# A change to a kernel

A Trainium2 kernel in Tile for eight cores. Each change is traced through the code before it is run; then its result is given, and at the end why.

## The inputs

From the reference program:

~~~python
kernel_name = 'mk_conv_preact_d1_conv_nchw512_d28a3c'
_drawn_inputs = setup_float32
def setup_float32(seed: int = 0):
    np.random.seed(seed)
    _w = jnp.asarray
    def _rec_inputs():
        import jax
        import jax.numpy as jnp
        _gk = jax.random.key(0)
        x = -0.0002928 + 1 * jax.random.normal(jax.random.fold_in(_gk, 1), (4, 512, 64, 32), jnp.float32)
        return x
    x = _rec_inputs()
    def _L0_conv_setup():
        import jax, jax.numpy as jnp
        import numpy as np
        HEADS = 8
        EPS = 1e-05
        def _layernorm(x, gamma, beta):
            mu = jnp.mean(x, axis=-1, keepdims=True)
            var = jnp.var(x, axis=-1, keepdims=True)
            return (x - mu) * jax.lax.rsqrt(var + EPS) * gamma + beta
        key = jax.random.key(0)
        ks = jax.random.split(key, 4)
        dim = 512
        x = jax.random.normal(ks[0], (4, dim, 64, 32), dtype=jnp.float32)
        w_qkv = jax.random.normal(ks[1], (dim, 3 * dim), dtype=jnp.float32) * dim ** (-0.5)
        b_qkv = jnp.zeros((3 * dim,), jnp.float32)
        w_out = jax.random.normal(ks[2], (dim, dim), dtype=jnp.float32) * dim ** (-0.5)
        b_out = jnp.zeros((dim,), jnp.float32)
        gamma1 = jnp.ones((dim,), jnp.float32)
        beta1 = jnp.zeros((dim,), jnp.float32)
        gamma2 = jnp.ones((dim,), jnp.float32)
        beta2 = jnp.zeros((dim,), jnp.float32)
        return {'x': x, 'w_qkv': w_qkv, 'b_qkv': b_qkv, 'w_out': w_out, 'b_out': b_out, 'gamma1': gamma1, 'beta1': beta1, 'gamma2': gamma2, 'beta2': beta2}
    _L0_conv_all = _L0_conv_setup()
    _L0_conv_in = {k: v for k, v in _L0_conv_all.items() if k in ('w_qkv', 'b_qkv', 'w_out', 'b_out', 'gamma1', 'beta1', 'gamma2', 'beta2', )}
    del _L0_conv_all
    return {
        "x": x,
        "L0_conv_w_qkv": _L0_conv_in["w_qkv"],
        "L0_conv_b_qkv": _L0_conv_in["b_qkv"],
        "L0_conv_w_out": _L0_conv_in["w_out"],
        "L0_conv_b_out": _L0_conv_in["b_out"],
        "L0_conv_gamma1": _L0_conv_in["gamma1"],
        "L0_conv_beta1": _L0_conv_in["beta1"],
        "L0_conv_gamma2": _L0_conv_in["gamma2"],
        "L0_conv_beta2": _L0_conv_in["beta2"],
    }
def setup_float32(seed=0):
    import zlib
    import numpy as np
    out = dict(_drawn_inputs(seed))
    spreads = {'L0_conv_b_qkv': (0.0, 0.1),
     'L0_conv_b_out': (0.0, 0.1),
     'L0_conv_gamma1': (1.0, 0.2),
     'L0_conv_beta1': (0.0, 0.1),
     'L0_conv_gamma2': (1.0, 0.2),
     'L0_conv_beta2': (0.0, 0.1)}
    factors = {}
    for name, (base, spread) in spreads.items():
        noise = np.random.default_rng([zlib.crc32(name.encode()), seed]).standard_normal(out[name].shape)
        drawn = base * np.exp(spread * noise) if base else spread * noise
        out[name] = jnp.asarray(drawn.astype(out[name].dtype))
    for name, factor in factors.items():
        out[name] = (out[name] * factor).astype(out[name].dtype)
    return out
def setup_inputs():
    return {k: jnp.asarray(v).astype(jnp.bfloat16) for k, v in setup_float32(0).items()}
~~~

## The kernel

This version passes the check below.

~~~python
import ml_dtypes
import numpy as np
from concourse import bass, mybir
from concourse.replica_groups import get_cc_xor_peer_info
F32 = mybir.dt.float32
BF16 = mybir.dt.bfloat16
ACT = mybir.ActivationFunctionType
OP = mybir.AluOpType
ENG = mybir.EngineType
C = 512
CT = 4
TOK = 1024
DH = 64
NP = 4
KT = 8
NL = 4
LW = TOK // NL
CHUNKS = [(0, 256), (256, 256), (512, 256), (768, 128), (896, 128)]
NC_ = len(CHUNKS)
GROUPS = [list(range(8))]
SCALE = DH ** -0.5
def input_shard_spec():
    return {"x": (("core_a", "core_b"), None, "hbm", None)}
def kernel(tc, ins, outs):
    nc = tc.nc
    out = outs[0]
    x_d = ins["x"][0].rearrange("c f t -> c (f t)")
    out_d = out.rearrange("b (t p) f w -> b p t (f w)", p=128)
    with (
        tc.tile_pool(name="const", bufs=1) as cp,
        tc.tile_pool(name="work", bufs=2) as wp,
        tc.tile_pool(name="pt", bufs=12) as ptp,
        tc.tile_pool(name="sc", bufs=3, space=bass.MemoryType.PSUM) as scp,
        tc.tile_pool(name="acc", bufs=1, space=bass.MemoryType.PSUM) as accp,
        tc.tile_pool(name="tmp", bufs=1, space=bass.MemoryType.PSUM) as tmpp,
    ):
        x_sb = cp.tile([128, CT, TOK], BF16, name="x_sb")
        xh = cp.tile([128, CT, TOK], BF16, name="xh")
        res = x_sb
        wraw = cp.tile([128, CT, 3 * C], BF16, name="wraw")
        wg = cp.tile([128, CT, 3 * C], BF16, name="wg")
        woraw = cp.tile([128, CT, C], BF16, name="woraw")
        spare = wraw[:].rearrange("p t f -> p (t f)")
        wo = spare[:, 0:CT * C].rearrange("p (t f) -> p t f", t=CT)
        vecs = cp.tile([28, 128], BF16, name="vecs")
        vt = cp.tile([128, 28], F32, name="vt")
        vtb = cp.tile([128, 28], BF16, name="vtb")
        bvb = cp.tile([128, C], BF16, name="bvb")
        vbias = cp.tile([128, C], BF16, name="vbias")
        qb = cp.tile([128, NP], F32, name="qb")
        cvec = cp.tile([128, CT], F32, name="cvec")
        ident = cp.tile([128, 128], BF16, name="ident")
        ones = cp.tile([128, 512], BF16, name="ones")
        onec = cp.tile([128, 128], BF16, name="onec")
        gmat = cp.tile([128, 128], F32, name="gmat")
        eps = cp.tile([128, 1], F32, name="eps")
        stat = cp.tile([128, CT, 2], F32, name="stat")
        stat_r = cp.tile([128, CT, 2], F32, name="stat_r")
        ks = [[cp.tile([128, TOK], BF16, name=f"k{s}_{p}") for p in range(NP)] for s in "or"]
        vs = [[cp.tile([128, KT, 2, DH + 1], BF16, name=f"v{s}_{p}") for p in range(NP)] for s in "or"]
        qs = [cp.tile([128, TOK], BF16, name=f"q_{p}") for p in range(NP)]
        o_sb = [spare[:, 2048 + 4 * q0:2048 + 4 * (q0 + w)].rearrange("p (i f) -> p i f", f=C) for q0, w in CHUNKS]
        fin = [cp.tile([128, CT, w], BF16, name=f"fin{i}") for i, (_, w) in enumerate(CHUNKS)]
        allf = [cp.tile([128, 7, CT, w], BF16, name=f"allf{i}") for i, (_, w) in enumerate(CHUNKS)]
        shared = [stat_r[:]] + [t[:] for t in ks[1]] + [t[:] for t in vs[1]] + [t[:] for t in allf]
        nc.scalar.preload_act_table_set("natural_log_exp_and_others")
        with tc.collective(replica_groups=GROUPS, sems=2 + 2 * NP + 2 * NC_, shared_outs=shared) as cc:
            s_stat, s_k0b, *rest = cc.sems
            s_k, s_v, s_n, s_f = rest[:NP], rest[NP:2 * NP], rest[2 * NP:2 * NP + NC_], rest[2 * NP + NC_:]
            def to_sibling(dst, src, sem):
                n = 0
                for arm in tc.SwitchCoreId([ENG.Pool], n=128):
                    peer = get_cc_xor_peer_info(arm.logical, 1)
                    n = peer.peer_dma_mask.bit_count()
                    cc.remote_dma(dst, src, remote_sem=sem, pid=peer.peer_pid,
                                  routing_id=peer.peer_routing_id, dma_engine_mask=peer.peer_dma_mask)
                cc.wait_inc(sem, n, acquire=[dst])
            def to_rank0(ci):
                q0, w = CHUNKS[ci]
                for arm in tc.SwitchCoreId([ENG.Pool, ENG.SP], n=128):
                    r = arm.logical % 8
                    base = arm.logical - r
                    if r:
                        peer = get_cc_xor_peer_info(arm.logical, r)
                        cc.remote_dma(allf[ci][:, r - 1], fin[ci][:], remote_sem=(s_n if r < 4 else s_f)[ci], pid=peer.peer_pid,
                                      routing_id=peer.peer_routing_id, dma_engine_mask=peer.peer_dma_mask)
                    else:
                        nc.sync.dma_start(out=out_d[0, :, :, q0:q0 + w], in_=fin[ci][:])
                        for sem, rs in ((s_n[ci], range(1, 4)), (s_f[ci], range(4, 8))):
                            n = sum(get_cc_xor_peer_info(base + i, i).peer_dma_mask.bit_count() for i in rs)
                            cc.wait_inc(sem, n, acquire=[allf[ci][:, rs[0] - 1:rs[-1]]])
                            for i in rs:
                                off = TOK * (i % 2) + q0
                                nc.sync.dma_start(out=out_d[i // 2, :, :, off:off + w], in_=allf[ci][:, i - 1])
            for eng, t in ((nc.sync, 0), (nc.scalar, 1), (nc.sync, 3), (nc.scalar, 2)):
                eng.dma_start(out=x_sb[:, t, :], in_=x_d[128 * t:128 * (t + 1), :])
            wq_d = ins["L0_conv_w_qkv"].rearrange("(t p) f -> p t f", p=128)
            for eng, i, n in ((nc.sync, 0, "gamma1"), (nc.sync, 1, "beta1"), (nc.scalar, 2, "gamma2"), (nc.scalar, 3, "beta2"),
                              (nc.scalar, 4, "b_out")):
                eng.dma_start(out=vecs[4 * i:4 * i + 4, :], in_=ins["L0_conv_" + n].rearrange("(t p) -> t p", p=128))
            nc.sync.dma_start(out=vecs[20:24, :], in_=ins["L0_conv_b_qkv"][0:C].rearrange("(t p) -> t p", p=128))
            for j in (1, 0):
                nc.sync.dma_start(out=wraw[:, :, C * j:C * (j + 1)], in_=wq_d[:, :, C * j:C * (j + 1)])
            grp = np.arange(128) // 16
            nc.gpsimd.dma_start(out=ident[:], in_=nc.inline_tensor(np.eye(128).astype(ml_dtypes.bfloat16), name="ident_c")[:])
            nc.gpsimd.dma_start(out=gmat[:], in_=nc.inline_tensor(((grp[:, None] == grp[None, :]) / 32.0).astype(np.float32), name="gmat_c")[:])
            nc.vector.memset(ones[:], 1.0)
            nc.vector.memset(onec[:], 1.0 / C)
            nc.vector.memset(eps[:], 1e-5)
            for p in range(NP):
                nc.vector.memset(vs[0][p][:, :, :, DH:DH + 1], 1.0)
            gam1, bet1, gam2, bet2, bo, bq = (vt[:, 4 * i:4 * i + 4] for i in range(6))
            bet1b, bet2b = vtb[:, 4:8], vtb[:, 12:16]
            def tmp_ps(shape=(128, 512), dt=F32):
                return tmpp.tile(list(shape), dt, name="tmp")
            def scale_w(j, p0, p1, eng, ts=range(CT)):
                for t in ts:
                    cs = slice(C * j + 128 * p0, C * j + 128 * p1)
                    if eng is nc.scalar:
                        nc.scalar.activation(wg[:, t, cs], wraw[:, t, cs], ACT.Copy, scale=gam1[:, t:t + 1])
                    else:
                        eng.tensor_scalar(wg[:, t, cs], wraw[:, t, cs], gam1[:, t:t + 1], None, OP.mult)
            def warm(n, mv=None):
                ps = accp.tile([128, 512], F32, name="acc")
                for _ in range(n):
                    nc.tensor.matmul(ps[:], ones[:, 0:128], ones[:] if mv is None else mv, start=True, stop=True)
            with tc.manual_schedule(engines={ENG.PE, ENG.Activation, ENG.DVE}):
                for t in range(3):
                    bs = wp.tile([128, 2, 6], F32, name="bs", bufs=3)
                    for j in range(2):
                        nc.vector.bn_stats(bs[:, j, :], x_sb[:, t, 512 * j:512 * (j + 1)])
                    nc.vector.bn_aggr(stat[:, t, :], bs[:])
                junk = xh[:, 0, :]
                nc.scalar.activation(junk, x_sb[:, 3, :], ACT.Copy, scale=1.0 / TOK, accum_out=stat[:, 3, 0:1])
                nc.scalar.activation(junk, x_sb[:, 3, :], ACT.Square, scale=1.0 / 32.0, accum_out=stat[:, 3, 1:2])
                msq = wp.tile([128, 3], F32, name="msq", bufs=1)
                nc.vector.tensor_tensor(msq[:], stat[:, 0:3, 0], stat[:, 0:3, 0], OP.mult)
                nc.vector.tensor_tensor(stat[:, 0:3, 1], stat[:, 0:3, 1], msq[:], OP.add)
                to_sibling(stat_r[:], stat[:], s_stat)
                for dst in (wraw[:, 0, 2 * C:2 * C + 1], bvb[:, 0:1], woraw[:, 0, 0:1]):
                    nc.vector.tensor_copy(dst, stat[:, 0, 0:1])
                nc.sync.dma_start(out=wraw[:, :, 2 * C:3 * C], in_=wq_d[:, :, 2 * C:3 * C])
                nc.sync.dma_start(out=bvb[:], in_=ins["L0_conv_b_qkv"][2 * C:3 * C].unsqueeze(0).partition_broadcast(128))
                nc.sync.dma_start(out=woraw[:], in_=ins["L0_conv_w_out"].rearrange("(t p) f -> p t f", p=128))
                def put_vecs(a, b):
                    pv = tmp_ps((128, 28), BF16)
                    nc.tensor.transpose(pv[:, 0:b], vecs[0:b, :], ident[0:b, 0:b])
                    nc.vector.tensor_copy(vtb[:, a:b], pv[:, a:b])
                    nc.vector.tensor_copy(vt[:, a:b], vtb[:, a:b])
                def prep_bias():
                    ps = tmp_ps((128, NP))
                    for m in range(NP):
                        for t in range(CT):
                            nc.tensor.matmul(ps[:, m:m + 1], wraw[:, t, 128 * m:128 * (m + 1)], bet1b[:, t:t + 1], start=t == 0, stop=t == CT - 1)
                    nc.vector.tensor_tensor(qb[:], ps[:], bq, OP.add)
                warm(8, x_sb[:, 3, 0:512])
                put_vecs(0, 24)
                warm(6)
                scale_w(1, 0, 1, nc.vector)
                scale_w(0, 0, 1, nc.vector)
                scale_w(2, 0, 1, nc.gpsimd)
                scale_w(1, 1, NP, nc.gpsimd)
                ssum = wp.tile([128, CT, 2], F32, name="ssum", bufs=1)
                nc.vector.tensor_tensor(ssum[:], stat[:], stat_r[:], OP.add)
                gp = tmp_ps((128, CT, 2))
                nc.tensor.matmul(gp[:].rearrange("p a b -> p (a b)"), gmat[:], ssum[:].rearrange("p a b -> p (a b)"), start=True, stop=True)
                gv = wp.tile([128, CT], F32, name="gv", bufs=1)
                ga = cp.tile([128, CT], F32, name="ga")
                gd = cp.tile([128, CT], F32, name="gd")
                nc.scalar.activation(gv[:], gp[:, :, 0], ACT.Square)
                nc.vector.tensor_tensor(gv[:], gp[:, :, 1], gv[:], OP.subtract)
                nc.scalar.activation(ga[:], gv[:], ACT.Ln, bias=eps[:])
                nc.scalar.activation(ga[:], ga[:], ACT.Exp, scale=-0.5)
                nc.vector.scalar_tensor_tensor(gd[:], gp[:, :, 0], -1.0, ga[:], OP.mult, OP.mult)
                ln = {}
                def ln_g(j):
                    cs = slice(LW * j, LW * (j + 1))
                    gt = wp.tile([128, CT, LW], BF16, name="gt")
                    g2 = wp.tile([128, CT, LW], BF16, name="g2")
                    for t in range(2):
                        nc.scalar.activation(g2[:, t, :], x_sb[:, t, cs], ACT.Square, scale=ga[:, t:t + 1], bias=gd[:, t:t + 1])
                    for t in (2, 3, 0, 1):
                        nc.vector.tensor_scalar(gt[:, t, :], x_sb[:, t, cs], ga[:, t:t + 1], gd[:, t:t + 1], OP.mult, OP.add)
                    nc.vector.tensor_tensor(g2[:, 2:4, :], gt[:, 2:4, :], gt[:, 2:4, :], OP.mult)
                    ln[j] = [gt, g2]
                def ln_sum(j):
                    gt, g2 = ln[j]
                    ps = scp.tile([128, 1024], F32, name="sc")
                    st = ps[:, 0:512].rearrange("p (a b) -> p a b", a=2)
                    for t in (2, 3, 0, 1):
                        nc.tensor.matmul(st[:, 0, :], onec[:], gt[:, t, :], start=t == 2, stop=t == 1)
                    for t in (0, 1, 2, 3):
                        nc.tensor.matmul(st[:, 1, :], onec[:], g2[:, t, :], start=t == 0, stop=t == 3)
                    mu = wp.tile([128, LW], BF16, name="mu")
                    m2 = wp.tile([128, LW], F32, name="m2")
                    nc.scalar.activation(m2[:], st[:, 0, :], ACT.Square)
                    nc.scalar.activation(mu[:], st[:, 0, :], ACT.Copy)
                    ln[j] = [gt, ps, st, mu, m2]
                def ln_var(j):
                    gt, ps, st, mu, m2 = ln[j]
                    nc.vector.tensor_tensor(st[:, 1, :], st[:, 1, :], m2[:], OP.subtract)
                def ln_xc(j):
                    gt, ps, st, mu, m2 = ln[j]
                    xc = wp.tile([128, CT, LW], BF16, name="xc")
                    nc.vector.tensor_tensor(xc[:], gt[:], mu[:].unsqueeze(1).to_broadcast([128, CT, LW]), OP.subtract)
                    ln[j] = [ps, st, xc]
                def ln_rstd(j):
                    ps, st, xc = ln[j]
                    rr = wp.tile([128, LW], BF16, name="rr")
                    nc.scalar.activation(st[:, 1, :], st[:, 1, :], ACT.Ln, bias=eps[:])
                    nc.scalar.activation(rr[:], st[:, 1, :], ACT.Exp, scale=-0.5)
                    ln[j] = [ps, xc, rr]
                def kq_mm(j):
                    ps, xc, rr = ln[j]
                    for i, off in ((2, 0), (3, C)):
                        for t in range(CT):
                            nc.tensor.matmul(ps[:, LW * i:LW * (i + 1)], wg[:, t, off:off + 128], xc[:, t, :], start=t == 0, stop=t == CT - 1)
                def kq_evac(j):
                    ps, xc, rr = ln.pop(j)
                    cs = slice(LW * j, LW * (j + 1))
                    nc.vector.tensor_tensor(qs[0][:, cs], ps[:, 512:512 + LW], rr[:], OP.mult)
                    nc.vector.tensor_tensor(ks[0][0][:, cs], ps[:, 512 + LW:1024], rr[:], OP.mult)
                    nc.vector.tensor_scalar(qs[0][:, cs], qs[0][:, cs], qb[:, 0:1], None, OP.add)
                    if j % 2 == 1:
                        h = slice(512 * (j // 2), 512 * (j // 2) + 512)
                        to_sibling(ks[1][0][:, h], ks[0][0][:, h], s_k[0] if j == 1 else s_k0b)
                    for t in range(CT):
                        nc.gpsimd.tensor_tensor(xh[:, t, cs], xc[:, t, :], rr[:], OP.mult)
                def k_piece(p, j):
                    cs = slice(LW * j, LW * (j + 1))
                    ps = tmp_ps((128, LW))
                    for t in range(CT):
                        nc.tensor.matmul(ps[:], wg[:, t, C + 128 * p:C + 128 * (p + 1)], xh[:, t, cs], start=t == 0, stop=t == CT - 1)
                    nc.vector.tensor_copy(ks[0][p][:, cs], ps[:])
                    if j == NL - 1:
                        to_sibling(ks[1][p][:], ks[0][p][:], s_k[p])
                def q_piece(p, j):
                    cs = slice(LW * j, LW * (j + 1))
                    ps = tmp_ps((128, LW))
                    for t in range(CT):
                        nc.tensor.matmul(ps[:], wg[:, t, 128 * p:128 * (p + 1)], xh[:, t, cs], start=t == 0, stop=t == CT - 1)
                    nc.vector.tensor_scalar(qs[p][:, cs], ps[:], qb[:, p:p + 1], None, OP.add)
                def v_piece(p, j):
                    ps = tmp_ps((128, 2, 2, DH))
                    for i in range(2):
                        tt = 2 * j + i
                        for t in range(CT):
                            nc.tensor.matmul(ps[:, i].rearrange("p h d -> p (h d)"), xh[:, t, 128 * tt:128 * (tt + 1)],
                                             wg[:, t, 2 * C + 128 * p:2 * C + 128 * (p + 1)], start=t == 0, stop=t == CT - 1)
                    for i in range(2):
                        nc.vector.tensor_tensor(vs[0][p][:, 2 * j + i, :, 0:DH], ps[:, i],
                                                vbias[:, 128 * p:128 * (p + 1)].rearrange("p (h d) -> p h d", h=2), OP.add)
                    if j == NL - 1:
                        to_sibling(vs[1][p][:], vs[0][p][:], s_v[p])
                def nunits(c):
                    return 16 * CHUNKS[c][1] // 512
                accs = {}
                pts = {}
                def tiles_of(c, u):
                    n = 512 // CHUNKS[c][1]
                    s, k0 = divmod(n * u, KT)
                    return s, range(k0, k0 + n)
                def qk(n):
                    c, p, u = n
                    q0, w = CHUNKS[c]
                    s, kts = tiles_of(c, u)
                    ps = scp.tile([128, 1024], F32, name="sc")
                    for i, kt in enumerate(kts):
                        for hh in range(2):
                            rows = slice(64 * hh, 64 * hh + 64)
                            nc.tensor.matmul(ps[:, 512 * hh + w * i:512 * hh + w * (i + 1)], ks[s][p][rows, 128 * kt:128 * (kt + 1)],
                                             qs[p][rows, q0:q0 + w], start=True, stop=True)
                    pt = ptp.tile([128, 2, 512], BF16, name="pt")
                    nc.scalar.activation(pt[:].rearrange("p h k -> p (h k)"), ps[:], ACT.Exp, scale=SCALE)
                    pts[n] = pt
                def pv_(n):
                    c, p, u = n
                    q0, w = CHUNKS[c]
                    nq = w // 128
                    s, kts = tiles_of(c, u)
                    last = nunits(c) - 1
                    if u == 0:
                        accs[c, p] = accp.tile([128, nq, 2, DH + 1], F32, name="acc")
                    acc, pt = accs[c, p], pts.pop(n)
                    for i, kt in enumerate(kts):
                        for hh in range(2):
                            for qt in range(nq):
                                nc.tensor.matmul(acc[:, qt, hh, :], pt[:, hh, w * i + 128 * qt:w * i + 128 * (qt + 1)],
                                                 vs[s][p][:, kt, hh, :], start=u == 0 and i == 0 and hh == 0 and qt == 0,
                                                 stop=u == last and i == len(kts) - 1, skip_group_check=True)
                    if u == last:
                        rz = wp.tile([128, nq, 2, 1], F32, name="rz")
                        nc.vector.reciprocal(rz[:], acc[:, :, :, DH:DH + 1])
                        nc.vector.tensor_tensor(
                            o_sb[c][:, :, 128 * p:128 * (p + 1)].rearrange("p q (h d) -> p q h d", h=2),
                            acc[:, :, :, 0:DH], rz[:].to_broadcast([128, nq, 2, DH]), OP.mult)
                def finish_chunk(c):
                    q0, w = CHUNKS[c]
                    nq = w // 128
                    osb = o_sb[c]
                    on = wp.tile([128, nq, C], BF16, name="on")
                    onT = wp.tile([128, CT, w], BF16, name="onT")
                    mv = wp.tile([128, nq, 2], F32, name="mv")
                    rs = wp.tile([128, nq], F32, name="rs")
                    def stats():
                        for i in range(nq):
                            bs = wp.tile([128, 6], F32, name="bs2", bufs=4)
                            nc.vector.bn_stats(bs[:], osb[:, i, :])
                            nc.vector.bn_aggr(mv[:, i, :], bs[:])
                    def norm():
                        nc.scalar.activation(rs[:], mv[:, :, 1], ACT.Ln, bias=eps[:])
                        nc.scalar.activation(rs[:], rs[:], ACT.Exp, scale=-0.5)
                        for i in range(nq):
                            nc.vector.tensor_scalar(on[:, i, :], osb[:, i, :], mv[:, i, 0:1], rs[:, i:i + 1], OP.subtract, OP.mult)
                    def tr():
                        tp = tmp_ps((128, CT, w), BF16)
                        for i in range(nq):
                            for t in range(CT):
                                nc.tensor.transpose(tp[:, t, 128 * i:128 * (i + 1)], on[:, i, 128 * t:128 * (t + 1)], ident[:])
                        nc.vector.tensor_copy(onT[:], tp[:])
                    def proj(ct0, n):
                        ps = tmp_ps((128, n, w))
                        for i in range(n):
                            for t in range(CT):
                                nc.tensor.matmul(ps[:, i, :], wo[:, t, 128 * (ct0 + i):128 * (ct0 + i + 1)], onT[:, t, :], start=t == 0, stop=t == CT - 1)
                        nc.vector.tensor_tensor(fin[c][:, ct0:ct0 + n, :], ps[:], res[:, ct0:ct0 + n, q0:q0 + w], OP.add)
                        if ct0 + n == CT:
                            to_rank0(c)
                    n = 1 if w == 256 else 2
                    return [stats, norm, tr] + [lambda ct=ct: proj(ct, n) for ct in range(0, CT, n)]
                def prep_wo():
                    for t in range(CT):
                        nc.vector.tensor_scalar(wo[:, t, :], woraw[:, t, :], gam2[:, t:t + 1], None, OP.mult)
                    ps = tmp_ps((128, CT))
                    for m in range(CT):
                        for t in range(CT):
                            nc.tensor.matmul(ps[:, m:m + 1], woraw[:, t, 128 * m:128 * (m + 1)], bet2b[:, t:t + 1], start=t == 0, stop=t == CT - 1)
                    nc.vector.tensor_tensor(cvec[:], ps[:], bo, OP.add)
                    nc.vector.tensor_tensor(cvec[:], cvec[:], bet1, OP.add)
                def prep_res(t):
                    xg = wp.tile([128, TOK], BF16, name="xg")
                    nc.vector.tensor_scalar(xg[:], xh[:, t, :], gam1[:, t:t + 1], cvec[:, t:t + 1], OP.mult, OP.add)
                    nc.vector.tensor_tensor(res[:, t, :], xg[:], x_sb[:, t, :], OP.add)
                def prep_vbias():
                    ps = tmp_ps()
                    for t in range(CT):
                        nc.tensor.matmul(ps[:], bet1b[:, t:t + 1].to_broadcast([128, 128]), wraw[:, t, 2 * C:3 * C], start=t == 0, stop=t == CT - 1)
                    nc.vector.tensor_tensor(vbias[:], ps[:], bvb[:], OP.add)
                ln_g(0)
                warm(6)
                ln_g(1)
                ln_sum(0)
                ln_var(0)
                ln_xc(0)
                ln_rstd(0)
                warm(2)
                ln_sum(1)
                prep_bias()
                kq_mm(0)
                ln_var(1)
                kq_evac(0)
                ln_xc(1)
                ln_rstd(1)
                warm(4)
                qk((0, 0, 0))
                ln_g(2)
                kq_mm(1)
                kq_evac(1)
                ln_sum(2)
                qk((0, 0, 1))
                ln_var(2)
                ln_xc(2)
                ln_rstd(2)
                prep_vbias()
                qk((1, 0, 0))
                ln_g(3)
                kq_mm(2)
                qk((1, 0, 1))
                kq_evac(2)
                ln_sum(3)
                v_piece(0, 0)
                qk((0, 0, 2))
                ln_var(3)
                ln_xc(3)
                ln_rstd(3)
                qk((1, 0, 2))
                v_piece(0, 1)
                qk((2, 0, 0))
                kq_mm(3)
                kq_evac(3)
                qk((2, 0, 1))
                v_piece(0, 2)
                qk((2, 0, 2))
                v_piece(0, 3)
                head = [(0, 0, 0), (0, 0, 1), (1, 0, 0), (1, 0, 1), (0, 0, 2), (1, 0, 2), (2, 0, 0), (2, 0, 1), (2, 0, 2)]
                order = [(0, 0, 3), (1, 0, 3), (2, 0, 3)] + [(c, 0, u) for c in range(3) for u in range(4, 8)]
                order += [(c, p, u) for p in range(1, NP) for c in range(3) for u in range(8)]
                order += [(c, p, u) for c in (3, 4) for p in range(NP) for u in range(4)]
                pv_order = [(c, p, u) for p in range(NP) for c in range(3) for u in range(8)]
                pv_order += [(c, p, u) for c in (3, 4) for p in range(NP) for u in range(4)]
                nb = (len(order) + 1) // 2
                done = set(head)
                fill = {}
                load = {}
                def put(j, f, cost=1):
                    while load.get(j, 0) + cost > 1:
                        j += 1
                    load[j] = load.get(j, 0) + cost
                    fill.setdefault(j, []).append(f)
                    return j
                for i in range(4):
                    put(i, lambda i=i: scale_w(2, 1, NP, nc.vector, (i,)), 0)
                    put(i + 2, lambda i=i: scale_w(0, 1, NP, nc.vector, (i,)), 0)
                for p in range(1, NP):
                    b = 8 + 12 * (p - 1)
                    seq = [lambda i=i, p=p: k_piece(p, i) for i in range(NL)]
                    seq += [lambda i=i, p=p: v_piece(p, i) for i in range(NL)]
                    seq.insert(5, lambda p=p: q_piece(p, 0))
                    start, step = (0, 0.8) if p == 1 else (b - 10, 10 / 9)
                    for i, f in enumerate(seq):
                        put(int(start + step * i), f)
                    for i in range(1, 3):
                        put(b + 4 * i - 3, lambda i=i, p=p: q_piece(p, i))
                put(26, prep_wo, 0)
                for t in range(CT):
                    put(27 + t, lambda t=t: prep_res(t), 0)
                for p in range(NP):
                    put(32 + p, lambda p=p: q_piece(p, 3))
                k = 0
                for j in range(nb + 40):
                    if k == len(pv_order) and j >= nb and not fill:
                        break
                    avail = set(done)
                    for n in order[2 * j:2 * j + 2]:
                        qk(n)
                        done.add(n)
                    fs = fill.pop(j, [])
                    for f in fs:
                        f()
                    lag = len(done) - k
                    m = 3 if (lag > 5 and load.get(j, 0) == 0) else 2
                    for _ in range(m):
                        if k < len(pv_order) and pv_order[k] in (avail if j < nb else done):
                            c, p, u = pv_order[k]
                            pv_(pv_order[k])
                            k += 1
                            if p == NP - 1 and u == nunits(c) - 1:
                                if c < NC_ - 1:
                                    st_, nm, tr, *pj = finish_chunk(c)
                                    put(j + 1, st_, 0)
                                    put(j + 2, nm, 0)
                                    jj = put(j + 3, tr, 0.9)
                                    for g in pj:
                                        jj = put(jj + 1, g)
                                else:
                                    for g in finish_chunk(c):
                                        g()
~~~

## The check

Each version is built for the chip and then run in the instruction-level simulator with its race detector on. The run must end, and the outputs must be finite and agree with the reference within bounds. A version can fail by a data race, a semaphore race, a deadlock, NaN or inf, wrong values, a read of memory that it has not written, or a refusal by the build. The simulator fills memory that was never written with NaN and refuses most reads of bytes that still belong to an earlier tile. Tile gives a tile its slot at its first write; tiles of one tag take their slots in the order in which the code first writes them, while other ready work may be reordered; a deadlock over slots is found when the kernel is built. The race detector takes semaphore waits and drains, with what follows from them, as order. Queue order serves between TensorE's matmuls and transposes, except in the row-tile case below; on another engine it does not order a compute instruction's write after an earlier compute instruction's read, whatever the distance. It also counts as data races, when nothing orders them, two engines on one PSUM bank and 32-partition quadrant, reads included; two matmuls from different row tiles of one tiling mode into one bank and quadrant; and two Pool instructions in which different Q7 cores both read or both write the same 16 partitions, the cores being counted from each operand's start partition. A wait on an engine's compute instruction covers its earlier compute instructions. Most reads of SBUF or PSUM bytes last written under another tensor's name are refused, padding included.

## Change 1, to the kernel above

~~~diff
--- before.py
+++ after.py
@@ -17,6 +17,8 @@
 LW = TOK // NL
 CHUNKS = [(0, 256), (256, 256), (512, 256), (768, 128), (896, 128)]
 NC_ = len(CHUNKS)
+LAST = NC_ - 1
+OUT = [(256, 1280), (512, 1536), (0, 1792), (768, 1152), (896, 1024)]
 GROUPS = [list(range(8))]
 SCALE = DH ** -0.5
 def input_shard_spec():
@@ -60,8 +62,12 @@
         vs = [[cp.tile([128, KT, 2, DH + 1], BF16, name=f"v{s}_{p}") for p in range(NP)] for s in "or"]
         qs = [cp.tile([128, TOK], BF16, name=f"q_{p}") for p in range(NP)]
         o_sb = [spare[:, 2048 + 4 * q0:2048 + 4 * (q0 + w)].rearrange("p (i f) -> p i f", f=C) for q0, w in CHUNKS]
-        fin = [cp.tile([128, CT, w], BF16, name=f"fin{i}") for i, (_, w) in enumerate(CHUNKS)]
-        allf = [cp.tile([128, 7, CT, w], BF16, name=f"allf{i}") for i, (_, w) in enumerate(CHUNKS)]
+        allf = [cp.tile([128, 7, CT, w], BF16, name=f"allf{i}") for i, (_, w) in enumerate(CHUNKS[:LAST])]
+        allf.append(cp.tile([128, 4, CT, 2, CHUNKS[LAST][1]], BF16, name="allfl"))
+        fin = [cp.tile([128, CT, w], BF16, name=f"fin{i}")[:] for i, (_, w) in enumerate(CHUNKS[:LAST])]
+        fin.append(allf[LAST][:, 0, :, 0, :])
+        def slot(ci, r):
+            return allf[LAST][:, r // 2, :, r % 2, :] if ci == LAST else allf[ci][:, r - 1]
         shared = [stat_r[:]] + [t[:] for t in ks[1]] + [t[:] for t in vs[1]] + [t[:] for t in allf]
         nc.scalar.preload_act_table_set("natural_log_exp_and_others")
         with tc.collective(replica_groups=GROUPS, sems=2 + 2 * NP + 2 * NC_, shared_outs=shared) as cc:
@@ -76,24 +82,40 @@
                                   routing_id=peer.peer_routing_id, dma_engine_mask=peer.peer_dma_mask)
                 cc.wait_inc(sem, n, acquire=[dst])
             def to_rank0(ci):
-                q0, w = CHUNKS[ci]
+                w = CHUNKS[ci][1]
                 for arm in tc.SwitchCoreId([ENG.Pool, ENG.SP], n=128):
                     r = arm.logical % 8
                     base = arm.logical - r
                     if r:
                         peer = get_cc_xor_peer_info(arm.logical, r)
-                        cc.remote_dma(allf[ci][:, r - 1], fin[ci][:], remote_sem=(s_n if r < 4 else s_f)[ci], pid=peer.peer_pid,
-                                      routing_id=peer.peer_routing_id, dma_engine_mask=peer.peer_dma_mask)
+                        for dst, src in ([(slot(ci, r)[:, t], fin[ci][:, t]) for t in range(CT)] if ci == LAST else [(slot(ci, r), fin[ci])]):
+                            cc.remote_dma(dst, src, remote_sem=(s_n if r < 4 else s_f)[ci], pid=peer.peer_pid,
+                                          routing_id=peer.peer_routing_id, dma_engine_mask=peer.peer_dma_mask)
                     else:
-                        nc.sync.dma_start(out=out_d[0, :, :, q0:q0 + w], in_=fin[ci][:])
+                        def put_out(i):
+                            o = OUT[ci][i % 2]
+                            nc.sync.dma_start(out=out_d[i // 2, :, :, o:o + w], in_=slot(ci, i) if i else fin[ci])
+                        if ci != LAST:
+                            put_out(0)
                         for sem, rs in ((s_n[ci], range(1, 4)), (s_f[ci], range(4, 8))):
                             n = sum(get_cc_xor_peer_info(base + i, i).peer_dma_mask.bit_count() for i in rs)
-                            cc.wait_inc(sem, n, acquire=[allf[ci][:, rs[0] - 1:rs[-1]]])
-                            for i in rs:
-                                off = TOK * (i % 2) + q0
-                                nc.sync.dma_start(out=out_d[i // 2, :, :, off:off + w], in_=allf[ci][:, i - 1])
+                            if ci != LAST:
+                                cc.wait_inc(sem, n, acquire=[allf[ci][:, rs[0] - 1:rs[-1]]])
+                                for i in rs:
+                                    put_out(i)
+                            else:
+                                bs = range(rs[0] // 2, rs[-1] // 2 + 1)
+                                cc.wait_inc(sem, CT * n, acquire=[allf[ci][:, bs[0]:bs[-1] + 1]])
+                                for i in bs:
+                                    nc.sync.dma_start(out=out_d[i, :, :, OUT[ci][0]:OUT[ci][0] + 2 * w],
+                                                      in_=allf[ci][:, i].rearrange("p t h q -> p t (h q)"))
             for eng, t in ((nc.sync, 0), (nc.scalar, 1), (nc.sync, 3), (nc.scalar, 2)):
-                eng.dma_start(out=x_sb[:, t, :], in_=x_d[128 * t:128 * (t + 1), :])
+                eng.dma_start(out=x_sb[:, t, 0:512], in_=x_d[128 * t:128 * (t + 1), 256:768])
+            x_t = x_d.rearrange("(t p) q -> p t q", p=128)
+            half = nc.sync.partition_id() % 2
+            nc.sync.dma_start(out=x_sb[:, :, 512:768], in_=x_t[:, :, bass.ds(half * 768, 256)])
+            nc.sync.dma_start(out=x_sb[:, :, 768:896], in_=x_t[:, :, bass.ds((1 - half) * 640 + 128, 128)])
+            nc.sync.dma_start(out=x_sb[:, :, 896:1024], in_=x_t[:, :, bass.ds((1 - half) * 896, 128)])
             wq_d = ins["L0_conv_w_qkv"].rearrange("(t p) f -> p t f", p=128)
             for eng, i, n in ((nc.sync, 0, "gamma1"), (nc.sync, 1, "beta1"), (nc.scalar, 2, "gamma2"), (nc.scalar, 3, "beta2"),
                               (nc.scalar, 4, "b_out")):
@@ -125,14 +147,17 @@
                 for _ in range(n):
                     nc.tensor.matmul(ps[:], ones[:, 0:128], ones[:] if mv is None else mv, start=True, stop=True)
             with tc.manual_schedule(engines={ENG.PE, ENG.Activation, ENG.DVE}):
-                for t in range(3):
-                    bs = wp.tile([128, 2, 6], F32, name="bs", bufs=3)
-                    for j in range(2):
-                        nc.vector.bn_stats(bs[:, j, :], x_sb[:, t, 512 * j:512 * (j + 1)])
-                    nc.vector.bn_aggr(stat[:, t, :], bs[:])
-                junk = xh[:, 0, :]
-                nc.scalar.activation(junk, x_sb[:, 3, :], ACT.Copy, scale=1.0 / TOK, accum_out=stat[:, 3, 0:1])
-                nc.scalar.activation(junk, x_sb[:, 3, :], ACT.Square, scale=1.0 / 32.0, accum_out=stat[:, 3, 1:2])
+                bs = wp.tile([128, 3, 2, 6], F32, name="bs", bufs=1)
+                junk = xh[:, 0, 0:512]
+                part = wp.tile([128, 2, 2], F32, name="part", bufs=1)
+                for j in range(2):
+                    for t in (0, 1, 2):
+                        nc.vector.bn_stats(bs[:, t, j, :], x_sb[:, t, 512 * j:512 * (j + 1)])
+                        if j == 1:
+                            nc.vector.bn_aggr(stat[:, t, :], bs[:, t])
+                    nc.scalar.activation(junk, x_sb[:, 3, 512 * j:512 * (j + 1)], ACT.Copy, scale=1.0 / TOK, accum_out=part[:, j, 0:1])
+                    nc.scalar.activation(junk, x_sb[:, 3, 512 * j:512 * (j + 1)], ACT.Square, scale=1.0 / 32.0, accum_out=part[:, j, 1:2])
+                nc.vector.tensor_tensor(stat[:, 3, :], part[:, 0, :], part[:, 1, :], OP.add)
                 msq = wp.tile([128, 3], F32, name="msq", bufs=1)
                 nc.vector.tensor_tensor(msq[:], stat[:, 0:3, 0], stat[:, 0:3, 0], OP.mult)
                 nc.vector.tensor_tensor(stat[:, 0:3, 1], stat[:, 0:3, 1], msq[:], OP.add)
@@ -255,6 +280,7 @@
                 def nunits(c):
                     return 16 * CHUNKS[c][1] // 512
                 accs = {}
+                bsl = cp.tile([128, NP, 6], F32, name="bsl")
                 pts = {}
                 def tiles_of(c, u):
                     n = 512 // CHUNKS[c][1]
@@ -294,6 +320,8 @@
                         nc.vector.tensor_tensor(
                             o_sb[c][:, :, 128 * p:128 * (p + 1)].rearrange("p q (h d) -> p q h d", h=2),
                             acc[:, :, :, 0:DH], rz[:].to_broadcast([128, nq, 2, DH]), OP.mult)
+                        if c == LAST:
+                            nc.vector.bn_stats(bsl[:, p, :], o_sb[c][:, 0, 128 * p:128 * (p + 1)])
                 def finish_chunk(c):
                     q0, w = CHUNKS[c]
                     nq = w // 128
@@ -326,21 +354,40 @@
                         nc.vector.tensor_tensor(fin[c][:, ct0:ct0 + n, :], ps[:], res[:, ct0:ct0 + n, q0:q0 + w], OP.add)
                         if ct0 + n == CT:
                             to_rank0(c)
+                    def tail():
+                        nc.vector.bn_aggr(mv[:, 0, :], bsl[:])
+                        warm(5)
+                        norm()
+                        ps = scp.tile([128, 1024], F32, name="sc")
+                        tp = scp.tile([128, CT, w], BF16, name="sc")
+                        for t in range(CT):
+                            nc.tensor.transpose(tp[:, t, :], on[:, 0, 128 * t:128 * (t + 1)], ident[:])
+                        for h in range(2):
+                            nc.vector.tensor_copy(onT[:, 2 * h:2 * h + 2, :], tp[:, 2 * h:2 * h + 2, :])
+                        for t in range(CT):
+                            for ct in range(CT):
+                                nc.tensor.matmul(ps[:, w * ct:w * (ct + 1)], wo[:, t, 128 * ct:128 * (ct + 1)], onT[:, t, :],
+                                                 start=t == 0 and ct == 0, stop=t == CT - 1, skip_group_check=True)
+                        nc.vector.tensor_tensor(fin[c], ps[:, 0:CT * w].rearrange("p (t q) -> p t q", t=CT), res[:, :, q0:q0 + w], OP.add)
+                        to_rank0(c)
+                    if c == LAST:
+                        return [tail]
                     n = 1 if w == 256 else 2
                     return [stats, norm, tr] + [lambda ct=ct: proj(ct, n) for ct in range(0, CT, n)]
-                def prep_wo():
-                    for t in range(CT):
-                        nc.vector.tensor_scalar(wo[:, t, :], woraw[:, t, :], gam2[:, t:t + 1], None, OP.mult)
+                def prep_wo(t):
+                    nc.vector.tensor_scalar(wo[:, t, :], woraw[:, t, :], gam2[:, t:t + 1], None, OP.mult)
+                def prep_cvec():
                     ps = tmp_ps((128, CT))
                     for m in range(CT):
                         for t in range(CT):
                             nc.tensor.matmul(ps[:, m:m + 1], woraw[:, t, 128 * m:128 * (m + 1)], bet2b[:, t:t + 1], start=t == 0, stop=t == CT - 1)
                     nc.vector.tensor_tensor(cvec[:], ps[:], bo, OP.add)
                     nc.vector.tensor_tensor(cvec[:], cvec[:], bet1, OP.add)
-                def prep_res(t):
-                    xg = wp.tile([128, TOK], BF16, name="xg")
-                    nc.vector.tensor_scalar(xg[:], xh[:, t, :], gam1[:, t:t + 1], cvec[:, t:t + 1], OP.mult, OP.add)
-                    nc.vector.tensor_tensor(res[:, t, :], xg[:], x_sb[:, t, :], OP.add)
+                def prep_res(t, j):
+                    cs = slice(LW * j, LW * (j + 1))
+                    xg = wp.tile([128, LW], BF16, name="xg")
+                    nc.gpsimd.tensor_scalar(xg[:], xh[:, t, cs], gam1[:, t:t + 1], cvec[:, t:t + 1], OP.mult, OP.add)
+                    nc.gpsimd.tensor_tensor(res[:, t, cs], xg[:], x_sb[:, t, cs], OP.add)
                 def prep_vbias():
                     ps = tmp_ps()
                     for t in range(CT):
@@ -421,9 +468,11 @@
                         put(int(start + step * i), f)
                     for i in range(1, 3):
                         put(b + 4 * i - 3, lambda i=i, p=p: q_piece(p, i))
-                put(26, prep_wo, 0)
+                put(18, prep_cvec, 0)
                 for t in range(CT):
-                    put(27 + t, lambda t=t: prep_res(t), 0)
+                    put(19 + t, lambda t=t: prep_wo(t), 0)
+                for i in range(CT * NL):
+                    put(20 + i, lambda i=i: prep_res(i % CT, i // CT), 0)
                 for p in range(NP):
                     put(32 + p, lambda p=p: q_piece(p, 3))
                 k = 0
@@ -439,11 +488,13 @@
                         f()
                     lag = len(done) - k
                     m = 3 if (lag > 5 and load.get(j, 0) == 0) else 2
+                    ended = False
                     for _ in range(m):
-                        if k < len(pv_order) and pv_order[k] in (avail if j < nb else done):
+                        if not ended and k < len(pv_order) and pv_order[k] in (avail if j < nb else done):
                             c, p, u = pv_order[k]
                             pv_(pv_order[k])
                             k += 1
+                            ended = u == nunits(c) - 1
                             if p == NP - 1 and u == nunits(c) - 1:
                                 if c < NC_ - 1:
                                     st_, nm, tr, *pj = finish_chunk(c)
~~~

### Trace

1. The hunks in order.
   - Constants: `LAST = 4` and an `OUT` offset table.
   - Tiles: `allf[4]` becomes "allfl" `[128, 4, CT, 2, 128]`; `fin[4]` becomes its view `[:, 0, :, 0, :]`; `slot` is added.
   - `to_rank0`: four remote DMAs per sender for the last chunk, `CT * n` waits, merged output DMAs.
   - x loads: static columns 256:768, then three loads offset by `half`.
   - Statistics: `bs` `[128,3,2,6]`, `part`, half-width `junk`.
   - `bsl` and a `bn_stats` in `pv_`.
   - `tail()`: tags "acc" and "sc".
   - `prep_wo` is split, `prep_cvec` is new, `prep_res` moves to Pool in quarters.
   - Fill positions move, and an `ended` flag limits pv.

2. Token permutation. For half 0, columns 512:768 hold tokens 0:256, 768:896 hold 768:896 and 896:1024 hold 896:1024. For half 1 they hold 768:1024, 128:256 and 0:128. Output offsets:
   - chunk 0: 256 and 1024+256=1280
   - chunk 1: 512 and 1536
   - chunk 2: 0 and 1024+768=1792
   - chunk 3: 768 and 1152
   - chunk 4: 896 and 1024

   All match `OUT`. The largest source ends are 768+256, 768+128 and 896+128, all at most 1024. Keys and values share one order, so softmax sums are unaffected, as are the group sums. The sibling uses its own order consistently for K and V. The old code's `i % 2` offset already ties odd ranks to the second half; whether `partition_id()` has the same parity is not printed, though the name implies it.

3. The last chunk's slots. Rank r writes `allf[4][:, r//2, :, r%2]`; rank 0's own result is (0,0). Ranks 1..7 take (0,1), (1,0) ... (3,1), so no bytes collide. Source and destination pieces are both `[128,128]` after `[:, t]`. Bytes per partition are 4·4·2·128·2 = 8192, against 7168+1024 before.

4. Do the waits count correctly? Each sender issues CT DMAs, each adding its mask's bit count. `s_n` collects ranks 1..3 and waits for 4n; `s_f` collects ranks 4..7 likewise. A full total cannot be met while a piece is outstanding. The acquired blocks are range(0,2) and range(2,4), which cover those ranks. The merged output `896:1152` holds half 0 in 128 columns, then half 1; `"p t h q -> p t (h q)"` gives that order.

5. Block 0 also contains rank 0's `fin[4]`, written by DVE under the same tile. Can the output DMA run ahead of it? `to_rank0(c)` is traced after the `tensor_tensor(fin[c], ...)`, and both the acquire and the DMA name those bytes, so tracked dependencies order them. On the other ranks the DMA source is the locally written slot (0,0), which no peer targets. Any special rule of `shared_outs` on local writes is not printed.

6. Statistics. `part[:, j]` holds sum/1024 and sum of squares/1024 for each half; the DVE add forms `stat[:, 3]`. All of `part` is written before that add. `bn_aggr` on `bs[:, t]` sees `[128,2,6]`, after j=1. ACT overwriting `junk` is a tracked write, and nobody reads it. ACT waits on no DVE result here, so the fixed orders form no cycle.

7. Relocated preparation. `wo` overlies `wraw` elements 0:2048. The `wraw` readers are the `scale_w` fills at trips 0..5, the earlier Pool scaling, `prep_bias` and `prep_vbias`; `prep_wo` starts at trip 19, later than all. `cvec` is written at 18, before `prep_res` at 20..35. Pool operands `xh`, `xg`, `x_sb`, `gam1` and `cvec` are all SBUF, as the Trainium skill's PSUM page requires of GpSimd. Its GPSIMD page warns that consecutive Pool instructions are no barrier between cores; here every operand starts at partition 0 with 128 partitions, so each core rereads only its own part, and Tile supplies the wait for `xg`.

8. Does `ended` let exponentials outgrow the 12 "pt" slots? `done` starts at 9.
   - j=0: k=2; j=1: k=4.
   - j=2: (0,0,5) is not in `avail`, so k=5.
   - j=3: k=7.
   - j=4: (0,0,7) ends the unit, so k=8 (previously 9).
   - j=5: both qk calls give done=21, hence 13 live tiles.

   So the second exp waits for a slot. Is that a cycle? PE issues both qk, then fills, then pv. That one waiting exp holds one of three "sc" slots, so PE's qk is not blocked. The trip-5 fills evacuate through DVE, and pv (1,0,0) uses an old pt. It frees a slot, and the exp proceeds.

9. Does the lag grow further? The later units have eight pv calls and align with two per trip: k=10,12,14,16 at j=5..8, and then k=2j. Piece loads occupy trips 0..19 and 21..37. At j=20 m=3, but indices 38 and 39 end a unit, so k=40. Peak stays 13 and the lag after pv is 11. Three slots of "sc" would tolerate 15. At 38 and 39 three each bring k to 80.

10. ACT norms sit behind exps, so a blocked exp could stall a transpose. Chunk 0 finishes at 39: stats 40, norm 41, tr 42, proj 43..46. By j=40 the peak lag is 11, and after j=42 it is 7, so no exp is blocked then. Chunk 1 finishes at 42 (tr at 47), chunk 2 at 46 (tr at 52), chunk 3 at 54 (tr 57, proj 58, 59). k is 122 after 59, then 124, 126 and 128 at 62, where `tail` runs. The loop bound of 100 is ample. All `prep_res` writes precede proj in code.

11. `tail`. `bsl` has four `bn_stats` rows written under c==LAST for p=0..3, each over 128 values, and is aggregated after p=3. `warm(5)` takes "acc" only after DVE's last accumulator reads; nobody reads it. `tp` and `ps` take two of three "sc" slots, and earlier holders are finished exps. `tp` is written first, with no wait on `ps`.

12. Accumulation in `ps`: four ranges of 128 fp32 make 2048 bytes, one bank. Only t=0, ct=0 has start. The skill's PSUM page states that this clears the bank's bits, so ct=1..3 first overwrite, then accumulate at t=1..3. PE program order keeps this sound. The DVE copies from `tp` are traced after all four transposes and share their bank, so Tile serialises them; projection writes a different slot. The final DVE add has one PSUM input, with shapes `[128,4,128]` throughout. `norm` with nq=1 fits `rs[:, 0:1]`.

13. Space: `xg` falls by 2·1536 bytes, against about 100 for `bsl` and little for `part`. No shortage arises.

14. Forecast: the riskiest new access is the local `fin[4]` inside the shared "allfl", closed by disjoint `slot` bytes and by `acquire=[allf[ci][:, bs[0]:bs[-1] + 1]]`. The 13-tile pt peak closes through the pv that follows in the same trip. Residual doubt rests on the register-offset load and on unseen collective rules. A pass is expected.

Verdict before the run: it passes the check (chance of passing: 77 in 100).

### Result

The version passed the check.

## Why change 1 passed

A near version was refused by the build:

~~~text
AssertionError: expected contiguous dims after the partition dim: ap=[[4096, 128], [256, 4], [1, 128]]
~~~

From that version to this one:

~~~diff
--- before.py
+++ after.py
@@ -89,6 +89,7 @@
                     if r:
                         peer = get_cc_xor_peer_info(arm.logical, r)
-                        cc.remote_dma(slot(ci, r), fin[ci], remote_sem=(s_n if r < 4 else s_f)[ci], pid=peer.peer_pid,
-                                      routing_id=peer.peer_routing_id, dma_engine_mask=peer.peer_dma_mask)
+                        for dst, src in ([(slot(ci, r)[:, t], fin[ci][:, t]) for t in range(CT)] if ci == LAST else [(slot(ci, r), fin[ci])]):
+                            cc.remote_dma(dst, src, remote_sem=(s_n if r < 4 else s_f)[ci], pid=peer.peer_pid,
+                                          routing_id=peer.peer_routing_id, dma_engine_mask=peer.peer_dma_mask)
                     else:
                         def put_out(i):
@@ -105,5 +106,5 @@
                             else:
                                 bs = range(rs[0] // 2, rs[-1] // 2 + 1)
-                                cc.wait_inc(sem, n, acquire=[allf[ci][:, bs[0]:bs[-1] + 1]])
+                                cc.wait_inc(sem, CT * n, acquire=[allf[ci][:, bs[0]:bs[-1] + 1]])
                                 for i in bs:
                                     nc.sync.dma_start(out=out_d[i, :, :, OUT[ci][0]:OUT[ci][0] + 2 * w],
~~~

The riskiest place is the last chunk's send. `slot(ci, r)` on `allf[LAST]` takes `[:, r // 2, :, r % 2, :]`, and `fin[LAST]` is the same kind of view, so the four `t` rows lie 256 elements apart with 128 taken from each.

The near version passed these views whole to `cc.remote_dma`. The build refused it with `expected contiguous dims after the partition dim: ap=[[4096, 128], [256, 4], [1, 128]]`. That pattern fits both operands, and the message does not say which was checked. The deciding rule comes from the message.

This version splits with `[:, t]`, leaving 128 contiguous elements per partition in each of four DMAs. Chunks 0 to 3 still send contiguous `CT * w` blocks. In the kernel before the change, the last chunk's `allf[ci][:, r - 1]` and its own `fin` tile were contiguous too.

Four DMAs add four times the mask's bits, so `cc.wait_inc(sem, CT * n, ...)` must follow. It declares the count that later reads of the `acquire=` blocks wait for. Declaring only `n` beside four sends was not run. The acquired blocks 0:2 and 2:4 cover ranks 1 to 3 and 4 to 7, and the merged output DMA reads those same blocks.

On a chip. No chip run of this version is shown, and a pass in the simulator leaves that open.

The trace in hindsight. The forecast was right. Step 7's list of `wraw` readers is incomplete: it leaves out DVE's `scale_w(1, 0, 1, nc.vector)` and `scale_w(0, 0, 1, nc.vector)`. Both stand well before trip 19 in the code, so the step's conclusion holds. Step 4 settled the `CT * n` totals. Step 3 set down the `[128,128]` pieces after `[:, t]`, but only as matching shapes: it did not ask why the send is split, and the contiguity requirement was never named. Step 14 ranked the local `fin[4]` as riskiest instead.

The recount of steps 8 to 10 agrees: 13 live "pt" tiles, `k` of 80 after trip 39, and the tail at trip 62.

Step 2 left the parity of `partition_id()` unseen, and step 5 the rules of `shared_outs`. The pass settles both for the simulator, as well as the register-offset load named in step 14.

To carry over. When a remote DMA's buffer is re-laid so that a sender's slot becomes a strided view, check that each operand is contiguous after the partition dim, and that the declared wait counts every DMA the split creates.
